# Attention scratch layouts in DRAM, group-major Q/K parts, and fewer, larger DMAs for operand loads and output stores

A Trainium2 kernel in raw Bass, reviewed for correctness before it was run.

## The reference

~~~python
import numpy as np
import jax
import jax.numpy as jnp
def _softmax(x, axis=-1):
    return jax.nn.softmax(x, axis=axis)
def _gelu(x):
    return jax.nn.gelu(x, approximate=True)
def _silu(x):
    return jax.nn.silu(x)
def _sigmoid(x):
    return jax.nn.sigmoid(x)
def _layernorm(x, axis=-1, eps=1e-05):
    m = jnp.mean(x, axis=axis, keepdims=True)
    v = jnp.var(x, axis=axis, keepdims=True)
    return (x - m) / jnp.sqrt(v + eps)
def _scatter_add(tgt, idx, src, axis=0):
    return tgt.at[idx].add(src)
def _segment_sum(src, seg, n):
    return jax.ops.segment_sum(src, seg, n)
kernel_name = 'mk_seq_preln_d1_jaxref_r8_77fbf1'
def setup_inputs(seed: int=0):
    np.random.seed(seed)
    _w = jnp.asarray
    def _L0_attn_setup():
        import jax, jax.numpy as jnp
        import numpy as np
        N_HEADS = 16
        key = jax.random.key(seed)
        ks = jax.random.split(key, 9)
        B, S, D = (2, 256, 256)
        s = 0.02
        return {'X': jax.random.normal(ks[0], (B, S, D), jnp.float32), 'Wq': jax.random.normal(ks[1], (D, D), jnp.float32) * s, 'bq': jax.random.normal(ks[2], (D,), jnp.float32) * s, 'Wk': jax.random.normal(ks[3], (D, D), jnp.float32) * s, 'bk': jax.random.normal(ks[4], (D,), jnp.float32) * s, 'Wv': jax.random.normal(ks[5], (D, D), jnp.float32) * s, 'bv': jax.random.normal(ks[6], (D,), jnp.float32) * s, 'Wo': jax.random.normal(ks[7], (D, D), jnp.float32) * s, 'bo': jax.random.normal(ks[8], (D,), jnp.float32) * s}
    _L0_attn_in = _L0_attn_setup()
    def _L0_ffn_setup():
        import jax, jax.numpy as jnp
        import numpy as np
        K_TOP = 2
        key = jax.random.key(seed)
        k0, k1, k2 = jax.random.split(key, 3)
        B, S, D, E, F = (4, 256, 256, 8, 256)
        x = jax.random.normal(k0, (B, S, D), dtype=jnp.float32)
        Wr = jax.random.normal(k1, (D, E), dtype=jnp.float32) * 0.02
        We = jax.random.normal(k2, (E, D, F), dtype=jnp.float32) * 0.02
        be = jnp.zeros((E, F), dtype=jnp.float32)
        return {'x': x, 'Wr': Wr, 'We': We, 'be': be}
    _L0_ffn_in = _L0_ffn_setup()
    _d = {'L0_attn_X': _L0_attn_in['X'], 'L0_attn_Wq': _L0_attn_in['Wq'], 'L0_attn_bq': _L0_attn_in['bq'], 'L0_attn_Wk': _L0_attn_in['Wk'], 'L0_attn_bk': _L0_attn_in['bk'], 'L0_attn_Wv': _L0_attn_in['Wv'], 'L0_attn_bv': _L0_attn_in['bv'], 'L0_attn_Wo': _L0_attn_in['Wo'], 'L0_attn_bo': _L0_attn_in['bo'], 'L0_ffn_Wr': _L0_ffn_in['Wr'], 'L0_ffn_We': _L0_ffn_in['We'], 'L0_ffn_be': _L0_ffn_in['be']}
    _x0 = _d['L0_attn_X']
    _d['L0_attn_X'] = jax.random.normal(jax.random.fold_in(jax.random.key(seed), 1), (1, 2048, 256), dtype=_x0.dtype)
    del _x0
    return _d
def reference(L0_attn_X, L0_attn_Wq, L0_attn_bq, L0_attn_Wk, L0_attn_bk, L0_attn_Wv, L0_attn_bv, L0_attn_Wo, L0_attn_bo, L0_ffn_Wr, L0_ffn_We, L0_ffn_be):
    def _L0_attn_ref(X, Wq, bq, Wk, bk, Wv, bv, Wo, bo):
        import jax, jax.numpy as jnp
        import numpy as np
        N_HEADS = 16
        B, S, D = X.shape
        H = N_HEADS
        d_head = D // H
        scale = jnp.asarray(1.0 / np.sqrt(np.sqrt(d_head)), X.dtype)
        Q = (X @ Wq.T + bq).reshape(B, S, H, d_head) * scale
        K = (X @ Wk.T + bk).reshape(B, S, H, d_head) * scale
        V = (X @ Wv.T + bv).reshape(B, S, H, d_head)
        scores = jnp.einsum('bqhd,bkhd->bhqk', Q, K)
        causal = jnp.tril(jnp.ones((S, S), bool))
        scores = jnp.where(causal[None, None], scores, -jnp.inf)
        attn = jax.nn.softmax(scores.astype(jnp.float32), axis=-1).astype(X.dtype)
        out = jnp.einsum('bhqk,bkhd->bqhd', attn, V).reshape(B, S, D)
        return out @ Wo.T + bo
    def _L0_ffn_ref(x, Wr, We, be):
        import jax, jax.numpy as jnp
        import numpy as np
        K_TOP = 2
        logits = jnp.einsum('bsd,de->bse', x, Wr)
        w, sel = jax.lax.top_k(logits, K_TOP)
        w = jax.nn.softmax(w, axis=-1)
        E = We.shape[0]
        gate = jnp.einsum('bsk,bske->bse', w, jax.nn.one_hot(sel, E, dtype=w.dtype))
        out = jnp.zeros(x.shape[:2] + (We.shape[2],), dtype=x.dtype)
        for e in range(E):
            out = out + gate[..., e:e + 1] * (jnp.einsum('bsd,df->bsf', x, We[e]) + be[e])
        return out
    x = L0_attn_X
    x = x + _L0_attn_ref(_layernorm(x, axis=-1), L0_attn_Wq, L0_attn_bq, L0_attn_Wk, L0_attn_bk, L0_attn_Wv, L0_attn_bv, L0_attn_Wo, L0_attn_bo)
    x = x + _L0_ffn_ref(_layernorm(x, axis=-1), L0_ffn_Wr, L0_ffn_We, L0_ffn_be)
    return x
_drawn_inputs = setup_inputs
def setup_inputs(seed=0):
    import zlib
    import numpy as np
    out = dict(_drawn_inputs(seed))
    spreads = {'L0_ffn_be': (0.0, 0.1)}
    factors = {'L0_attn_Wq': 8.0,
     'L0_attn_bq': 8.0,
     'L0_attn_Wk': 8.0,
     'L0_attn_bk': 8.0,
     'L0_attn_Wv': 4.347,
     'L0_attn_bv': 2.722}
    for name, (base, spread) in spreads.items():
        noise = np.random.default_rng([zlib.crc32(name.encode()), seed]).standard_normal(out[name].shape)
        drawn = base * np.exp(spread * noise) if base else spread * noise
        out[name] = jnp.asarray(drawn.astype(out[name].dtype))
    for name, factor in factors.items():
        out[name] = (out[name] * factor).astype(out[name].dtype)
    return out
~~~

## The kernel before

This version passed the check below.

Parts that the change does not touch are left out, as marked.

~~~python
from contextlib import ExitStack
import concourse.bass as bass
from concourse import mybir
from concourse.alu_op_type import AluOpType as ALU
F32 = mybir.dt.float32
BF16 = mybir.dt.bfloat16
U32 = mybir.dt.uint32
ACT = mybir.ActivationFunctionType
AX = mybir.AxisListType
P = 128
S = 2048
D = 256
H = 16
DH = D // H
E = 8
F = 256
EPS = 1e-5
NEG = -1e30
FC = D // P
NT = S // P
CW = 512
NC = S // CW
TC = CW // P
HG = 4
NG = H // HG
Q_PARTS = (0, 0, 0, 1, 1, 2)
K_PARTS = (0, 1, 2, 0, 1, 0)
TERMS = len(Q_PARTS)
SR = TERMS * DH
SX = SR + 3
VW = 32
M_RING = 3
M_LAG = 12
def max_stream():
    out = []
    for c in range(NC):
        blocks = [("max", c, t, j, kc) for t in range(TC) for j in range(HG) for kc in range(c + 1)]
        out += blocks[:M_LAG] + [("turn", (c - 1) % NC)] + blocks[M_LAG:]
    return out
STREAM = max_stream()
SN = len(STREAM)
M_END = [max(i for i, m in enumerate(STREAM) if m[0] == "max" and m[1] == c) for c in range(NC)]
LEAD = 92
# ... lines 44 to 50 left out
STEPS = [(c, kt) for c in range(NC) for kt in range(TC * (c + 1))]
SS = len(STEPS)
C_END = [max(s for s, (c, _) in enumerate(STEPS) if c == cc) for cc in range(NC)]
PV_LAG = 2
P_SLOTS = 4
DIAGS = NC * TC
# ... lines 57 to 61 left out
def body_stream():
# ... lines 63 to 66 left out
    for s in range(SS):
# ... lines 68 to 73 left out
        out.append(mine)
    return out
BODY = body_stream()
def stream_place(i, following):
    return SN - LEAD + i if following else i - LEAD
TURNS_BEFORE = sum(m[0] == "turn" for m in STREAM[1 + M_LAG:LEAD])
def turn_number(place):
    return 1 + TURNS_BEFORE + sum(m[0] == "turn" for m in (STREAM[LEAD:] + STREAM[:LEAD])[:place])
def build_program(nc, X, WqT, WkT, WvT, WoT, bq, bk, bv, bo, Wr, We, be, ident, trimask, out):
    ctx = ExitStack()
    with ctx:
        def sb(name, shape, dt=F32):
            return ctx.enter_context(nc.sbuf_tensor(name, shape, dt))
        def sem(name):
            return ctx.enter_context(nc.semaphore(name))
        qk_d = nc.dram_tensor("qk_parts", [2, 3, D, S], BF16, kind="Internal").ap()
        num_d = nc.dram_tensor("attn_num", [D, S], F32, kind="Internal").ap()
        den_d = nc.dram_tensor("attn_den", [H, S], F32, kind="Internal").ap()
        rden_d = nc.dram_tensor("attn_rden", [H, S], F32, kind="Internal").ap()
        x_sb = sb("x_sb", [P, NT, D])
        wq, wk, wv, wo = (sb(n, [P, FC, D]) for n in ("wq", "wk", "wv", "wo"))
        we_sb = sb("we_sb", [P, FC, E * F])
        wr_sb = sb("wr_sb", [P, FC, E])
        be_sb = sb("be_sb", [E, F])
        bv_sb = sb("bv_sb", [P, D])
        bo_sb = sb("bo_sb", [P, D])
        bqk = sb("bqk", [P, 2, FC])
        bqk_half = sb("bqk_half", [P, 2, FC])
        id_f = sb("id_f", [P, P])
        id_b = sb("id_b", [P, P], BF16)
        tri = sb("tri", [P, CW])
        iota = sb("iota", [P, E])
        ones = sb("ones", [3, CW], BF16)
        parts = sb("parts", [P, 2, 3, CW], BF16)
        V = sb("V", [P, NT, D])
        Vg = [sb(f"Vg{b}", [P, NT, HG, VW]) for b in range(2)]
        Qo = [sb(f"Qo{b}", [P, NC, HG, CW], BF16) for b in range(2)]
        Ko = [sb(f"Ko{b}", [P, HG, S], BF16) for b in range(2)]
        probs = sb("probs", [P, P_SLOTS, HG, CW])
        O_sb = sb("O_sb", [P, 2, CW])
        junk = sb("junk", [P, M_RING, CW], BF16)
        pm = sb("pm", [P, NC, HG * TC, NC])
        mx = sb("mx", [P, HG * TC])
        mr = sb("mr", [P, HG * TC])
# ... lines 118 to 126 left out
        den_c = sb("den_c", [P, H * S // P])
        rden_c = sb("rden_c", [P, H * S // P])
        lg = sb("lg", [P, TC, E])
        top = sb("top", [P, TC, 8])
# ... lines 131 to 135 left out
        gw = sb("gw", [P, TC, 2])
        g1 = sb("g1", [P, TC, E])
        g2 = sb("g2", [P, TC, E])
        gT = sb("gT", [E, CW])
        gates = sb("gates", [P, 2, TC, E])
        q1f = Qo[1][:, :, :, :].rearrange("p c j w -> p (c j w)").bitcast(F32)
        xT = Ko[1][:, :, :].rearrange("p j s -> p (j s)").bitcast(F32).rearrange("p (f s) -> p f s", f=FC)
        xh = q1f[:, 0:2 * TC * D].rearrange("p (b t d) -> p b t d", b=2, t=TC)
        qf = q1f[:, 2048:3072].rearrange("p (b w) -> p b w", b=2)
        r1 = q1f[:, 3072:4096].rearrange("p (b w) -> p b w", b=2)
        pr = probs[:, :, :, :].rearrange("p a j w -> p (a j w)")
        nm = pr[:, 0:2048].rearrange("p (b f w) -> p b f w", b=2, f=FC)
        rd = pr[:, 2048:4096].rearrange("p (b f w) -> p b f w", b=2, f=FC)
        at = pr[:, 4096:5120].rearrange("p (f w) -> p f w", f=FC)
        xh2 = pr[:, 5120:6144].rearrange("p (t d) -> p t d", t=TC)
        xT2 = pr[:, 6144:8192].rearrange("p (b f w) -> p b f w", b=2, f=FC)
        yb = V[:, 0:2 * TC, :].rearrange("p (b t) d -> p b t d", b=2)
        ST = [ctx.enter_context(nc.psum_tensor(f"ST{i}", [P, 2, CW], F32)) for i in range(2)]
        MB = [ctx.enter_context(nc.psum_tensor(f"MB{i}", [P, CW], F32)) for i in range(M_RING)]
        OB = ctx.enter_context(nc.psum_tensor("OB", [P, CW], F32))
        PB = [OB, MB[2]]
        ring4 = [ST[0][:, 0, :], ST[0][:, 1, :], ST[1][:, 0, :], ST[1][:, 1, :]]
        x_loaded = [sem(f"x_loaded{c}") for c in range(NC)]
        id_loaded, w_loaded, v_loaded, e_loaded = sem("id_loaded"), sem("w_loaded"), sem("v_loaded"), sem("e_loaded")
# ... lines 160 to 162 left out
        ln_step = sem("ln_step")
        xh_ready = sem("xh_ready")
        pro_ready, pro_done = sem("pro_ready"), sem("pro_done")
        bias_ready = sem("bias_ready")
        qf_ready, high_ready, rest_ready, mid_ready, low_ready = (
            sem(n) for n in ("qf_ready", "high_ready", "rest_ready", "mid_ready", "low_ready"))
        parts_stored = [sem(f"parts_stored{i}") for i in range(2)]
        vg_set, vg_ready = sem("vg_set"), sem("vg_ready")
        ones_ready, ones_placed = sem("ones_ready"), [sem(f"ones_placed{b}") for b in range(2)]
        xb_ready, iota_ready = sem("xb_ready"), sem("iota_ready")
        first_ops = [sem(f"first_ops{c}") for c in range(NC)]
        ops_loaded = [sem(f"ops_loaded{b}") for b in range(2)]
        m_ready, m_done = sem("m_ready"), sem("m_done")
        folded = sem("folded")
        mpost_step = sem("mpost_step")
# ... lines 178 to 181 left out
        o_out = sem("o_out")
        o_stored = [sem(f"o_stored{i}") for i in range(2)]
        den_loaded, rden_ready, rden_stored = sem("den_loaded"), sem("rden_ready"), sem("rden_stored")
        at_loaded = [sem(f"at_loaded{i}") for i in range(2)]
# ... lines 186 to 193 left out
        BANK_PARTS = {"T": 1, "QK": 2, "V": 2}
        M_AFTER = 6
# ... lines 196 to 212 left out
        PLAN = prologue_plan()
        DONE = [item for item, part in PLAN if part == BANK_PARTS.get(item[0], 1) - 1]
        PRO = [item for item in DONE if item[0] != "M"]
        M_CHUNK_START = [0] + [e + 1 for e in M_END[:-1]]
        block = ctx.enter_context(nc.Block())
        @block.sync
        def _(sp):
# ... lines 220 to 225 left out
            sp.dma_start(id_f[:, :], ident).then_inc(id_loaded, 16)
            sp.dma_start(wq[:, :, :], WqT.rearrange("(a p) n -> p a n", p=P)).then_inc(w_loaded, 16)
            sp.dma_start(wk[:, :, :], WkT.rearrange("(a p) n -> p a n", p=P)).then_inc(w_loaded, 16)
            load_x(1)
            for side, b in enumerate((bq, bk)):
                sp.dma_start(bqk[:, side, :], b.rearrange("(a p) -> p a", p=P),
                             allow_slow_non_contiguous=True).then_inc(w_loaded, 16)
            sp.dma_start(wv[:, :, :], WvT.rearrange("(a p) n -> p a n", p=P)).then_inc(v_loaded, 16)
            for c in range(2, NC):
                load_x(c)
            sp.dma_start(tri[:, :], trimask).then_inc(tri_loaded, 16)
            sp.dma_start(bv_sb[:, :], bv.partition_broadcast(P)).then_inc(biases_loaded, 16)
            sp.dma_start(bo_sb[:, :], bo.partition_broadcast(P)).then_inc(biases_loaded, 16)
            def store_parts(v, c, f, side):
                sp.wait_ge(low_ready, v + 1)
                dst = qk_d[side, :, P * f:P * (f + 1), CW * c:CW * (c + 1)].rearrange("a f q -> f a q")
                sp.dma_start(dst, parts[:, v % 2, :, :]).then_inc(parts_stored[v % 2], 16)
            def load_first(c):
                sp.wait_ge(parts_stored[0], 16 * (c + 1))
                sp.wait_ge(parts_stored[1], 16 * (c + 1))
                for n in range(TERMS):
                    rows = slice(DH * n, DH * (n + 1))
                    cols = slice(CW * c, CW * (c + 1))
                    sp.dma_start(Qo[0][rows, c, :, :], qk_d[0, Q_PARTS[n], 0:HG * DH, cols]
                                 .rearrange("(j d) q -> d j q", d=DH)).then_inc(first_ops[c], 16)
                    sp.dma_start(Ko[0][rows, :, cols], qk_d[1, K_PARTS[n], 0:HG * DH, cols]
                                 .rearrange("(j d) q -> d j q", d=DH)).then_inc(first_ops[c], 16)
            def load_group(b, row):
                for n in range(TERMS):
                    rows = slice(DH * n, DH * (n + 1))
                    for c in range(NC):
                        src = qk_d[0, Q_PARTS[n], bass.ds(row, HG * DH), CW * c:CW * (c + 1)]
                        sp.dma_start(Qo[b][rows, c, :, :], src.rearrange("(j d) q -> d j q", d=DH))\
                          .then_inc(ops_loaded[b], 16)
                    src = qk_d[1, K_PARTS[n], bass.ds(row, HG * DH), :]
                    sp.dma_start(Ko[b][rows, :, :], src.rearrange("(j d) q -> d j q", d=DH))\
                      .then_inc(ops_loaded[b], 16)
            def place_row(b, c, slot, m_seen):
                sp.wait_ge(m_done, m_seen)
                for n in range(3):
                    sp.dma_start(Qo[b][SR + n:SR + n + 1, c, :, :], mT[HG * TC * n:HG * TC * (n + 1), slot, :])\
                      .then_inc(mrow[slot], 16)
            def place_ones(b):
                sp.wait_ge(ones_ready, 1)
                sp.dma_start(Ko[b][SR:SX, :, :].rearrange("p j (r w) -> p (j r) w", w=CW),
                             ones[:, :].unsqueeze(1).broadcast_to([3, HG * NC, CW])).then_inc(ones_placed[b], 16)
            v = 0
            place_ones(0)
            for item in DONE:
                if item[0] == "QK":
                    _, c, f, side = item
                    store_parts(v, c, f, side)
                    if f == 0 and side == 1:
                        load_first(c)
                    v += 1
# ... lines 281 to 283 left out
            sp.dma_start(wo[:, :, :], WoT.rearrange("(a p) n -> p a n", p=P)).then_inc(e_loaded, 16)
            sp.dma_start(wr_sb[:, :, :], Wr.rearrange("(a p) e -> p a e", p=P)).then_inc(e_loaded, 16)
            for e in range(E):
                sp.dma_start(we_sb[:, :, F * e:F * (e + 1)], We[e].rearrange("(a p) f -> p a f", p=P))\
                  .then_inc(e_loaded, 16)
            sp.dma_start(be_sb[:, :], be).then_inc(e_loaded, 16)
            sp.wait_ge(parts_stored[0], 16 * 2 * NC)
            sp.wait_ge(parts_stored[1], 16 * 2 * NC)
            sp.wait_ge(st_ready, 1)
            place_ones(1)
            with sp.Fori(0, NG // 2) as it:
                for u in range(2):
                    m_base = LEAD + SN * (2 * it + u)
                    sp.wait_ge(st_ready, (2 * it + u) * (2 * SS) + 1)
                    sp.sem_inc(sp_passed, 1)
                    load_group(1 - u, (2 * it + 1) * (HG * DH) if u == 0 else (1 - it) * (2 * HG * DH))
                    for s in range(SS):
                        for i, following in BODY[s]:
                            if STREAM[i][0] == "turn":
                                c = STREAM[i][1]
                                b = 1 - u if following and i > M_LAG else u
                                place_row(b, c, (c + 1) % 2, m_base + (stream_place(i, following) + 1))
                        for c in range(NC):
                            if s == min(C_END[c] + PV_LAG + 1, SS - 1):
                                sp.wait_ge(o_out, (2 * it + u) * NC + (c + 2))
                                for j in range(HG):
                                    cols = slice(CW * c, CW * (c + 1))
                                    head = it * (2 * HG) + (u * HG + j)
                                    sp.dma_start(num_d[bass.ds(head * DH, DH), cols],
                                                 O_sb[32 * j:32 * j + DH, c % 2, :]).then_inc(o_stored[c % 2], 16)
                                    sp.dma_start(den_d[bass.ds(head, 1), cols],
                                                 O_sb[32 * j + DH:32 * j + DH + 1, c % 2, :])\
                                      .then_inc(o_stored[c % 2], 16)
            for i in range(2):
                sp.wait_ge(o_stored[i], 16 + 16 * 2 * HG * (NG * NC // 2))
            flat = "h (a w) -> (h a) w"
            sp.dma_start(den_c[:, :], den_d.rearrange(flat, w=H * S // P)).then_inc(den_loaded, 16)
            def load_num(c):
                for f in range(FC):
                    sp.dma_start(nm[:, c % 2, f, :], num_d[P * f:P * (f + 1), CW * c:CW * (c + 1)])\
                      .then_inc(at_loaded[c % 2], 16)
            def load_rden(c):
                for f in range(FC):
                    hs = P // DH
                    src = rden_d[hs * f:hs * (f + 1), CW * c:CW * (c + 1)]
                    sp.dma_start(rd[:, c % 2, f, :], src.unsqueeze(1).broadcast_to([hs, DH, CW]))\
                      .then_inc(at_loaded[c % 2], 16)
            sp.wait_ge(pv_done, P_SLOTS + NG * SS)
            load_num(0)
            load_num(1)
            sp.wait_ge(rden_ready, 1)
            sp.dma_start(rden_d.rearrange(flat, w=H * S // P), rden_c[:, :]).then_inc(rden_stored, 16)
            sp.wait_ge(rden_stored, 16)
            load_rden(0)
            load_rden(1)
            ov = out.rearrange("(n p) d -> n p d", p=P)
            for c in range(NC):
                if c + 2 < NC:
                    sp.wait_ge(at_ready, c + 1)
# ... lines 343 to 347 left out
            for i in range(2):
                sp.wait_ge(y_stored[i], 16 * NT // 2)
        @block.tensor
        def _(pe):
            def stream_entry(i, b, n, turn):
# ... lines 353 to 356 left out
                if m[0] == "turn":
                    if not (isinstance(turn, int) and turn == 0):
                        pe.wait_ge(mparts_ready, turn)
                    slot = (m[1] + 1) % 2
                    nc.tensor.transpose(bank[0:5 * HG * TC, 0:P // 2].bitcast(BF16),
                                        mparts[:, slot, :, :].rearrange("p a m -> p (a m)"), id_b[:, :])\
                      .then_inc(m_ready, 1)
                    return
                _, c, t, j, kc = m
                w = m_width(m)
                nc.tensor.matmul(bank[:, 0:w], Qo[b][0:SR, c, j, P * t:P * (t + 1)],
                                 Ko[b][0:SR, j, CW * kc:CW * kc + w], start=True, stop=True).then_inc(m_ready, 1)
            def pro_bank(n, item, part):
                if n >= 4 and part == 0:
                    pe.wait_ge(pro_done, n - 3)
                bank = ring4[n % 4]
                if item[0] == "T":
                    _, c, f = item
                    if f == 0:
                        pe.wait_ge(xh_ready, c + 1)
                    for t in range(TC):
                        last = nc.tensor.transpose(bank[:, P * t:P * (t + 1)], xh[:, c % 2, t, P * f:P * (f + 1)],
                                                   id_f[:, :])
                elif item[0] == "QK":
                    _, c, f, side = item
                    if part == 0:
                        pe.wait_ge(pro_done, 1 + PRO.index(("T", c, 1)))
                    last = nc.tensor.matmul(bank, (wq, wk)[side][:, part, P * f:P * (f + 1)],
                                            xT[:, part, CW * c:CW * (c + 1)], start=(part == 0), stop=(part == 1))
                else:
                    if n == PRO.index(("V", 0)) and part == 0:
                        pe.wait_ge(v_loaded, 16)
                    if part == 0:
                        pe.wait_ge(pro_done, 1 + PRO.index(("T", 2 * item[1] // TC, 1)))
                    kt = 2 * item[1] + part
                    for a in range(FC):
# ... lines 393 to 399 left out
            for item, part in PLAN:
                if item[0] != "M":
                    if item == ("QK", 0, 0, 0) and part == 0:
                        pe.wait_ge(w_loaded, 64)
                    pro_bank(n, item, part)
                    n += part == BANK_PARTS[item[0]] - 1
                    continue
                i = item[1]
                if i == 0:
                    pe.wait_ge(consts_ready, 2)
                if i in M_CHUNK_START:
                    pe.wait_ge(first_ops[M_CHUNK_START.index(i)], 16 * 2 * TERMS)
                stream_entry(i, 0, i, turns)
                turns += STREAM[i][0] == "turn"
            pe.wait_ge(pro_done, len(PRO))
            with pe.Fori(0, NG // 2) as it:
                for u in range(2):
                    g = 2 * it + u
                    m_base = LEAD + SN * g
                    def scores(s, j, u=u, g=g, it=it):
                        c, kt = STEPS[s]
                        w = CW - step_off(s)
                        if kt == 0 and j == 0:
                            slot = (c + 1) % 2
                            pe.wait_ge(mrow[slot], 48 * (2 * g + (c // 2 + 1)))
                        p = j // 2
                        if j % 2 == 0:
                            pe.wait_ge(exp_done, g * (2 * SS) + (2 * s + p + 1))
                        ins = nc.tensor.matmul(ST[p][:, j % 2, 0:w], Ko[u][0:SX, j, P * kt:P * (kt + 1)],
                                               Qo[u][0:SX, c, j, CW - w:CW], start=True, stop=True)
                        if j % 2:
                            ins.then_inc(st_ready, 1)
                    def values(s, u=u, g=g, it=it):
                        c, kt = STEPS[s]
                        w = CW - step_off(s)
                        if kt == 0:
                            pe.wait_ge(o_out, g * NC + (c + 1))
                        if diag(s) is None:
                            pe.wait_ge(exp_done, g * (2 * SS) + (2 * s + 2 + 2))
                        else:
                            pe.wait_ge(mask_done, g * DIAGS + (TC * c + diag(s) + 1))
                        for j in range(HG):
                            last = nc.tensor.matmul(
                                OB[32 * j:32 * j + VW, CW - w:CW], Vg[u][:, kt, j, :],
                                probs[:, s % P_SLOTS, j, 0:w], start=(kt == 0), stop=(kt == TC * (c + 1) - 1),
# ... lines 445 to 448 left out
                    for s in range(SS):
                        between = [[] for _ in range(HG + 1)]
                        for k, entry in enumerate(BODY[s]):
                            between[(2 * k + 1) * (HG + 1) // (2 * len(BODY[s]))].append(entry)
                        for j in range(HG + 1):
                            if j < HG:
                                scores(s, j)
                            elif s >= PV_LAG:
                                values(s - PV_LAG)
                            for i, following in between[j]:
                                if following and i == 0:
                                    pe.wait_ge(ops_loaded[1 - u], (it + 1) * (16 * TERMS * (NC + 1)))
                                place = stream_place(i, following)
                                stream_entry(i, 1 - u if following else u, m_base + place,
                                             NC * g + turn_number(place))
                    for s in range(SS - PV_LAG, SS):
                        values(s)
            pe.wait_ge(e_loaded, 16 * (3 + E))
            def project(c):
                pe.wait_ge(at_ready, c + 1)
                for h in range(2):
                    if c == 0:
                        if h == 0:
                            pe.wait_ge(o_out, NG * NC + 1)
                        else:
                            pe.wait_ge(m_done, LEAD + SN * NG)
                    else:
                        pe.wait_ge(yb_ready, 2 * (c - 1) + h + 1)
# ... lines 477 to 482 left out
            def turn(c):
                pe.wait_ge(xh2_ready, c + 1)
                for f in range(FC):
                    if c == 0:
                        pe.wait_ge(m_done, LEAD + SN * NG)
                    elif f == 0:
                        pe.wait_ge(lg_read, c)
# ... lines 490 to 500 left out
            def experts(c, t):
                for e2 in range(E // 2):
# ... lines 503 to 505 left out
                    elif n == 0:
                        pe.wait_ge(exp_done, 2 + NG * SS * 2)
                    for a in range(FC):
                        last = nc.tensor.matmul(ring4[n % 4], xT2[:, c % 2, a, P * t:P * (t + 1)],
# ... lines 510 to 541 left out
        def _(act):
            act.sem_inc(exp_done, 2)
            act.sem_inc(o_out, 1)
            act.wait_ge(w_loaded, 64)
            nc.scalar.activation(bqk_half[:, :, :], bqk[:, :, :], ACT.Copy, scale=0.5).then_inc(bias_ready, 1)
            act.wait_ge(bias_ready, 1)
            v = 0
            pending = None
            def middle(v):
                act.wait_ge(rest_ready, v + 1)
                nc.scalar.activation(parts[:, v % 2, 1, :], r1[:, v % 2, :], ACT.Copy).then_inc(mid_ready, 1)
            for n, item in enumerate(PRO):
                act.wait_ge(pro_ready, n + 1)
                bank = ring4[n % 4]
                if item[0] == "T":
                    _, c, f = item
                    nc.scalar.activation(xT[:, f, CW * c:CW * (c + 1)], bank, ACT.Copy).then_inc(pro_done, 1)
                elif item[0] == "V":
                    kt = 2 * item[1]
                    nc.scalar.activation(V[:, kt:kt + 2, :].rearrange("p t d -> p (t d)"), bank, ACT.Copy)\
                      .then_inc(pro_done, 1)
                else:
                    _, c, f, side = item
                    if v >= 2:
                        act.wait_ge(rest_ready, v - 1)
                        act.wait_ge(parts_stored[v % 2], 16 * (v // 2))
                    nc.scalar.activation(qf[:, v % 2, :], bank, ACT.Identity, bias=bqk_half[:, side, f:f + 1],
                                         scale=0.5).then_inc(pro_done, 1)
                    act.wait_ge(pro_done, n + 1)
                    nc.scalar.activation(parts[:, v % 2, 0, :], qf[:, v % 2, :], ACT.Copy).then_inc(high_ready, 1)
                    if v % 2:
                        middle(v - 1)
                        middle(v)
                    v += 1
            with act.Fori(0, NG // 2) as it:
                for u in range(2):
                    g = 2 * it + u
                    def read_out(c, g=g):
                        act.wait_ge(pv_done, P_SLOTS + g * SS + (C_END[c] + 1))
                        act.wait_ge(o_stored[c % 2], 16 + (2 * g + c // 2) * (16 * 2 * HG))
                        nc.scalar.activation(O_sb[:, c % 2, :], OB[:, :], ACT.Copy).then_inc(o_out, 1)
                    for s in range(SS):
                        w = CW - step_off(s)
                        for p in range(2):
                            act.wait_ge(st_ready, g * (2 * SS) + (2 * s + p + 1))
                            if p == 0:
                                act.wait_ge(pv_done, g * SS + (s + 1))
                            nc.scalar.activation(probs[:, s % P_SLOTS, 2 * p:2 * p + 2, 0:w], ST[p][:, :, 0:w], ACT.Exp)\
                              .then_inc(exp_done, 1)
                        for c in range(NC - 1):
# ... lines 592 to 594 left out
            for c in range(NC):
                for f in range(FC):
                    act.wait_ge(xt2_psum, 2 * c + f + 1)
                    if c >= 2 and f == 0:
                        act.wait_ge(ex_ready, (c - 1) * TC * (E // 2))
                    nc.scalar.activation(xT2[:, c % 2, f, :], MB[f][:, :], ACT.Copy).then_inc(xt2_ready, 1)
                act.wait_ge(gd_ready, c + 1)
                nc.scalar.activation(ge[:, :], gd[:, :], ACT.Exp).then_inc(ge_ready, 1)
                act.wait_ge(gt_psum, c + 1)
                if c >= 1:
                    act.wait_ge(gb_ready, 2 * c)
                nc.scalar.activation(gT[:, :], MB[1][0:E, :], ACT.Copy).then_inc(gt_ready, 1)
        @block.vector
        def _(dve):
            steps = [0]
            def link(ins):
                steps[0] += 1
                ins.then_inc(ln_step, 1)
                dve.wait_ge(ln_step, steps[0])
            def moments(n, tile):
# ... lines 615 to 641 left out
            def stream_entry(i, n, mrow_seen):
                m = STREAM[i]
                bank = MB[i % M_RING]
                dve.wait_ge(m_ready, n + 1)
                if m[0] == "turn":
                    slot = (m[1] + 1) % 2
                    if mrow_seen is not None:
                        dve.wait_ge(mrow[slot], mrow_seen)
                    nc.vector.tensor_copy(mT[:, slot, :], bank[0:3 * HG * TC, 0:P // 2].bitcast(BF16))\
                      .then_inc(m_done, 1)
# ... lines 652 to 657 left out
                else:
# ... lines 659 to 661 left out
                    nc.vector.tensor_tensor_reduce(
                        out=junk[:, i % M_RING, 0:w], in0=bank[:, 0:w], in1=tri[:, CW - w:CW], scale=1.0, scalar=NEG,
                        op0=ALU.add, op1=ALU.max, accum_out=pm[:, c, TC * j + t, kc:kc + 1]).then_inc(m_done, 1)
            def fold(c, n):
                dve.wait_ge(m_done, n + 1)
                nc.vector.tensor_reduce(mr[:, :], pm[:, c, :, :], AX.X, ALU.max, negate=True).then_inc(folded, 1)
            def x_moments(c):
                dve.wait_ge(x_loaded[c], 16)
                moments(c, lambda t: x_sb[:, TC * c + t, :])
            x_moments(0)
            for c in range(NC):
# ... lines 673 to 676 left out
                if c >= 2:
                    dve.wait_ge(pro_ready, 1 + PRO.index(("T", c - 2, 1)))
                scale(c, lambda t: x_sb[:, TC * c + t, :], lambda t: xh[:, c % 2, t, :], xh_ready)
            dve.wait_ge(id_loaded, 16)
# ... lines 681 to 684 left out
            for i in range(LEAD):
                stream_entry(i, i, None)
                if i in M_END:
                    fold(M_END.index(i), i)
            with dve.Fori(0, NG // 2) as it:
                for u in range(2):
                    g = 2 * it + u
                    m_base = LEAD + SN * g
                    for s in range(SS):
                        for i, following in BODY[s]:
                            seen = None
                            if STREAM[i][0] == "turn":
                                c = STREAM[i][1]
                                uses = {2: 1, 3: 1, 0: 2, 1: 2}[c]
                                seen = 48 * (2 * g + uses)
                            stream_entry(i, m_base + stream_place(i, following), seen)
                            if i in M_END:
                                fold(M_END.index(i), m_base + stream_place(i, following))
            dve.wait_ge(den_loaded, 16)
            nc.vector.reciprocal(rden_c[:, :], den_c[:, :]).then_inc(rden_ready, 1)
            def attn(c):
                dve.wait_ge(at_loaded[c % 2], 16 * 2 * FC * (c // 2 + 1))
                if c >= 1:
                    dve.wait_ge(wo_ready, 2 * c)
                nc.vector.tensor_tensor(at[:, :, :], nm[:, c % 2, :, :], rd[:, c % 2, :, :], ALU.mult)\
                  .then_inc(at_ready, 1)
            def residual(c):
                for h in range(2):
                    dve.wait_ge(wo_ready, 2 * c + h + 1)
                    rows = x_sb[:, TC * c + 2 * h:TC * c + 2 * h + 2, :].rearrange("p t d -> p (t d)")
                    nc.vector.tensor_tensor(rows, PB[h][:, :], rows, ALU.add).then_inc(x1_ready, 1)
                dve.wait_ge(x1_ready, 2 * (c + 1))
                if c >= 1:
# ... lines 718 to 755 left out
            def combine(c, t):
                y = yb[:, c % 2, t, :]
                for e2 in range(E // 2):
                    n = (TC * c + t) * (E // 2) + e2
                    dve.wait_ge(ex_ready, n + 1)
                    for h in range(2):
# ... lines 762 to 767 left out
                        else:
                            ins.then_inc(ex_done, 1)
                            dve.wait_ge(ex_done, n + 1)
            attn(0)
# ... lines 772 to 789 left out
        def _(pool):
            steps = [0]
            def link(ins):
                steps[0] += 1
                ins.then_inc(vg_set, 1)
                pool.wait_ge(vg_set, steps[0])
            def split_maxima(c, number):
                split = mparts[:, (c + 1) % 2, :, :]
                pool.wait_ge(folded, number)
                pool.sem_inc(pool_passed, 1)
                def step(k, ins):
                    ins.then_inc(mpost_step, 1)
                    pool.wait_ge(mpost_step, (number - 1) * 3 + k)
                    pool.sem_inc(pool_passed, 1)
# ... lines 804 to 817 left out
            def place_values(b, col):
# ... lines 819 to 821 left out
                pool.sem_inc(pool_passed, 1)
                nc.gpsimd.tensor_tensor(Vg[b][:, :, :, 0:DH], src, bias, ALU.add).then_inc(vg_ready, 1)
            link(nc.gpsimd.memset(neg_half[:, :], -0.5))
            for b in range(2):
# ... lines 826 to 835 left out
            for item in DONE:
# ... lines 837 to 839 left out
                elif item == ("V", NT // 2 - 1):
                    pool.wait_ge(biases_loaded, 32)
                    pool.wait_ge(pro_done, 1 + PRO.index(item))
                    place_values(0, 0)
                elif item[0] == "M" and item[1] in M_END:
# ... lines 845 to 867 left out
            for c in range(NC):
                rows = x_sb[:, TC * c:TC * (c + 1), :]
                nc.gpsimd.tensor_tensor(rows, rows, bo_sb[:, :].unsqueeze(1).broadcast_to([P, TC, D]), ALU.add)\
                    .then_inc(xb_ready, 1)
                if c == 0:
# ... lines 873 to 876 left out
def kernel(L0_attn_X, L0_attn_Wq, L0_attn_bq, L0_attn_Wk, L0_attn_bk, L0_attn_Wv, L0_attn_bv, L0_attn_Wo, L0_attn_bo,
           L0_ffn_Wr, L0_ffn_We, L0_ffn_be):
    import numpy as np
    import concourse.bacc as bacc
    from concourse.bass_utils import run_bass_kernel_spmd
    def lay(a):
        return np.ascontiguousarray(a)
    arrays = {
        "X": lay(np.asarray(L0_attn_X).reshape(S, D)),
        "WqT": lay(np.asarray(L0_attn_Wq).T), "WkT": lay(np.asarray(L0_attn_Wk).T),
        "WvT": lay(np.asarray(L0_attn_Wv).T), "WoT": lay(np.asarray(L0_attn_Wo).T),
        "bq": lay(L0_attn_bq), "bk": lay(L0_attn_bk), "bv": lay(L0_attn_bv), "bo": lay(L0_attn_bo),
        "Wr": lay(L0_ffn_Wr), "We": lay(L0_ffn_We), "be": lay(L0_ffn_be),
        "ident": np.eye(P, dtype=np.float32),
        "trimask": np.where(np.arange(CW)[None, :] - (CW - P) <= np.arange(P)[:, None], 0.0, NEG).astype(np.float32),
    }
    nc = bacc.Bacc("TRN2", target_bir_lowering=False, num_devices=1)
    args, feed = {}, {}
    for name, a in arrays.items():
        feed["in_" + name] = a
        args[name] = nc.dram_tensor("in_" + name, a.shape, mybir.dt.from_np(a.dtype), kind="ExternalInput").ap()
    shape, dtype = (S, D), np.dtype("float32")
    out = nc.dram_tensor("out_y", shape, mybir.dt.from_np(dtype), kind="ExternalOutput").ap()
    build_program(nc, out=out, **args)
    r = run_bass_kernel_spmd(nc, [feed], core_ids=[0])
    return r.results[0]["out_y"].reshape(1, S, D)
~~~

## The change

The change lays the DRAM scratch out in the order in which the attention loop reads it, so that many small strided DMAs become a few large ones. The host permutes the Q and K weight columns and biases to (group, d, head). Each half of a 128-row block of parts is then one group, and `qk_d` holds contiguous `[DH, HG*CW]` blocks per group, chunk and part. `Ko` becomes chunk-major, and `RUNS` replaces the six Q/K term pairs by three runs. The attention sums leave in one 128-partition store per chunk into `o_d`, from which numerators and denominators are read back.

~~~diff
--- before.py
+++ after.py
@@ -22,11 +22,11 @@
 NC = S // CW
 TC = CW // P
 HG = 4
 NG = H // HG
-Q_PARTS = (0, 0, 0, 1, 1, 2)
-K_PARTS = (0, 1, 2, 0, 1, 0)
-TERMS = len(Q_PARTS)
+PARTS = 3
+RUNS = [(0, 3, 0), (1, 2, 3), (2, 1, 5)]
+TERMS = sum(copies for _, copies, _ in RUNS)
 SR = TERMS * DH
 SX = SR + 3
 VW = 32
 M_RING = 3
@@ -85,12 +85,11 @@
         def sb(name, shape, dt=F32):
             return ctx.enter_context(nc.sbuf_tensor(name, shape, dt))
         def sem(name):
             return ctx.enter_context(nc.semaphore(name))
-        qk_d = nc.dram_tensor("qk_parts", [2, 3, D, S], BF16, kind="Internal").ap()
-        num_d = nc.dram_tensor("attn_num", [D, S], F32, kind="Internal").ap()
-        den_d = nc.dram_tensor("attn_den", [H, S], F32, kind="Internal").ap()
-        rden_d = nc.dram_tensor("attn_rden", [H, S], F32, kind="Internal").ap()
+        qk_d = nc.dram_tensor("qk_parts", [2, NG, NC, PARTS, DH, HG * CW], BF16, kind="Internal").ap()
+        o_d = nc.dram_tensor("attn_sums", [NC, H, VW, CW], F32, kind="Internal").ap()
+        rden_d = nc.dram_tensor("attn_rden", [NC, H, CW], F32, kind="Internal").ap()
         x_sb = sb("x_sb", [P, NT, D])
         wq, wk, wv, wo = (sb(n, [P, FC, D]) for n in ("wq", "wk", "wv", "wo"))
         we_sb = sb("we_sb", [P, FC, E * F])
         wr_sb = sb("wr_sb", [P, FC, E])
@@ -107,9 +106,9 @@
         parts = sb("parts", [P, 2, 3, CW], BF16)
         V = sb("V", [P, NT, D])
         Vg = [sb(f"Vg{b}", [P, NT, HG, VW]) for b in range(2)]
         Qo = [sb(f"Qo{b}", [P, NC, HG, CW], BF16) for b in range(2)]
-        Ko = [sb(f"Ko{b}", [P, HG, S], BF16) for b in range(2)]
+        Ko = [sb(f"Ko{b}", [P, NC, HG, CW], BF16) for b in range(2)]
         probs = sb("probs", [P, P_SLOTS, HG, CW])
         O_sb = sb("O_sb", [P, 2, CW])
         junk = sb("junk", [P, M_RING, CW], BF16)
         pm = sb("pm", [P, NC, HG * TC, NC])
@@ -138,9 +137,9 @@
         g2 = sb("g2", [P, TC, E])
         gT = sb("gT", [E, CW])
         gates = sb("gates", [P, 2, TC, E])
         q1f = Qo[1][:, :, :, :].rearrange("p c j w -> p (c j w)").bitcast(F32)
-        xT = Ko[1][:, :, :].rearrange("p j s -> p (j s)").bitcast(F32).rearrange("p (f s) -> p f s", f=FC)
+        xT = Ko[1][:, :, :, :].rearrange("p c j w -> p (c j w)").bitcast(F32).rearrange("p (f s) -> p f s", f=FC)
         xh = q1f[:, 0:2 * TC * D].rearrange("p (b t d) -> p b t d", b=2, t=TC)
         qf = q1f[:, 2048:3072].rearrange("p (b w) -> p b w", b=2)
         r1 = q1f[:, 3072:4096].rearrange("p (b w) -> p b w", b=2)
         pr = probs[:, :, :, :].rearrange("p a j w -> p (a j w)")
@@ -165,9 +164,9 @@
         pro_ready, pro_done = sem("pro_ready"), sem("pro_done")
         bias_ready = sem("bias_ready")
         qf_ready, high_ready, rest_ready, mid_ready, low_ready = (
             sem(n) for n in ("qf_ready", "high_ready", "rest_ready", "mid_ready", "low_ready"))
-        parts_stored = [sem(f"parts_stored{i}") for i in range(2)]
+        parts_stored = [[sem(f"parts_stored{i}{half}") for half in range(2)] for i in range(2)]
         vg_set, vg_ready = sem("vg_set"), sem("vg_ready")
         ones_ready, ones_placed = sem("ones_ready"), [sem(f"ones_placed{b}") for b in range(2)]
         xb_ready, iota_ready = sem("xb_ready"), sem("iota_ready")
         first_ops = [sem(f"first_ops{c}") for c in range(NC)]
@@ -237,38 +236,38 @@
             sp.dma_start(bv_sb[:, :], bv.partition_broadcast(P)).then_inc(biases_loaded, 16)
             sp.dma_start(bo_sb[:, :], bo.partition_broadcast(P)).then_inc(biases_loaded, 16)
             def store_parts(v, c, f, side):
                 sp.wait_ge(low_ready, v + 1)
-                dst = qk_d[side, :, P * f:P * (f + 1), CW * c:CW * (c + 1)].rearrange("a f q -> f a q")
-                sp.dma_start(dst, parts[:, v % 2, :, :]).then_inc(parts_stored[v % 2], 16)
+                for half in range(2):
+                    dst = qk_d[side, 2 * f + half, c].rearrange("a d (j q) -> (d j) a q", q=CW)
+                    sp.dma_start(dst, parts[P // 2 * half:P // 2 * (half + 1), v % 2, :, :])\
+                      .then_inc(parts_stored[v % 2][half], 16)
             def load_first(c):
-                sp.wait_ge(parts_stored[0], 16 * (c + 1))
-                sp.wait_ge(parts_stored[1], 16 * (c + 1))
-                for n in range(TERMS):
-                    rows = slice(DH * n, DH * (n + 1))
-                    cols = slice(CW * c, CW * (c + 1))
-                    sp.dma_start(Qo[0][rows, c, :, :], qk_d[0, Q_PARTS[n], 0:HG * DH, cols]
-                                 .rearrange("(j d) q -> d j q", d=DH)).then_inc(first_ops[c], 16)
-                    sp.dma_start(Ko[0][rows, :, cols], qk_d[1, K_PARTS[n], 0:HG * DH, cols]
-                                 .rearrange("(j d) q -> d j q", d=DH)).then_inc(first_ops[c], 16)
-            def load_group(b, row):
-                for n in range(TERMS):
-                    rows = slice(DH * n, DH * (n + 1))
-                    for c in range(NC):
-                        src = qk_d[0, Q_PARTS[n], bass.ds(row, HG * DH), CW * c:CW * (c + 1)]
-                        sp.dma_start(Qo[b][rows, c, :, :], src.rearrange("(j d) q -> d j q", d=DH))\
+                for slot in range(2):
+                    sp.wait_ge(parts_stored[slot][0], 16 * (c + 1))
+                for part, copies, block_ in RUNS:
+                    rows = slice(DH * block_, DH * (block_ + copies))
+                    sp.dma_start(Qo[0][rows, c, :, :], qk_d[0, 0, c, part].unsqueeze(0)
+                                 .broadcast_to([copies, DH, HG * CW])).then_inc(first_ops[c], 16)
+                    sp.dma_start(Ko[0][rows, c, :, :], qk_d[1, 0, c, 0:copies]).then_inc(first_ops[c], 16)
+            def load_group(b, group):
+                for part, copies, block_ in RUNS:
+                    rows = slice(DH * block_, DH * (block_ + copies))
+                    for copy in range(copies):
+                        at_ = DH * (block_ + copy)
+                        sp.dma_start(Qo[b][at_:at_ + DH, :, :, :],
+                                     qk_d[0, bass.ds(group, 1), :, part].rearrange("g c d q -> d (g c) q"))\
                           .then_inc(ops_loaded[b], 16)
-                    src = qk_d[1, K_PARTS[n], bass.ds(row, HG * DH), :]
-                    sp.dma_start(Ko[b][rows, :, :], src.rearrange("(j d) q -> d j q", d=DH))\
-                      .then_inc(ops_loaded[b], 16)
+                    sp.dma_start(Ko[b][rows, :, :, :], qk_d[1, bass.ds(group, 1), :, 0:copies]
+                                 .rearrange("g c a d q -> (a d) (g c) q")).then_inc(ops_loaded[b], 16)
             def place_row(b, c, slot, m_seen):
                 sp.wait_ge(m_done, m_seen)
                 for n in range(3):
                     sp.dma_start(Qo[b][SR + n:SR + n + 1, c, :, :], mT[HG * TC * n:HG * TC * (n + 1), slot, :])\
                       .then_inc(mrow[slot], 16)
             def place_ones(b):
                 sp.wait_ge(ones_ready, 1)
-                sp.dma_start(Ko[b][SR:SX, :, :].rearrange("p j (r w) -> p (j r) w", w=CW),
+                sp.dma_start(Ko[b][SR:SX, :, :, :].rearrange("p c j w -> p (c j) w"),
                              ones[:, :].unsqueeze(1).broadcast_to([3, HG * NC, CW])).then_inc(ones_placed[b], 16)
             v = 0
             place_ones(0)
             for item in DONE:
@@ -286,18 +285,19 @@
             for e in range(E):
                 sp.dma_start(we_sb[:, :, F * e:F * (e + 1)], We[e].rearrange("(a p) f -> p a f", p=P))\
                   .then_inc(e_loaded, 16)
             sp.dma_start(be_sb[:, :], be).then_inc(e_loaded, 16)
-            sp.wait_ge(parts_stored[0], 16 * 2 * NC)
-            sp.wait_ge(parts_stored[1], 16 * 2 * NC)
+            for slot in range(2):
+                for half in range(2):
+                    sp.wait_ge(parts_stored[slot][half], 16 * 2 * NC)
             sp.wait_ge(st_ready, 1)
             place_ones(1)
             with sp.Fori(0, NG // 2) as it:
                 for u in range(2):
                     m_base = LEAD + SN * (2 * it + u)
                     sp.wait_ge(st_ready, (2 * it + u) * (2 * SS) + 1)
                     sp.sem_inc(sp_passed, 1)
-                    load_group(1 - u, (2 * it + 1) * (HG * DH) if u == 0 else (1 - it) * (2 * HG * DH))
+                    load_group(1 - u, 2 * it + 1 if u == 0 else (1 - it) * 2)
                     for s in range(SS):
                         for i, following in BODY[s]:
                             if STREAM[i][0] == "turn":
                                 c = STREAM[i][1]
@@ -305,36 +305,34 @@
                                 place_row(b, c, (c + 1) % 2, m_base + (stream_place(i, following) + 1))
                         for c in range(NC):
                             if s == min(C_END[c] + PV_LAG + 1, SS - 1):
                                 sp.wait_ge(o_out, (2 * it + u) * NC + (c + 2))
-                                for j in range(HG):
-                                    cols = slice(CW * c, CW * (c + 1))
-                                    head = it * (2 * HG) + (u * HG + j)
-                                    sp.dma_start(num_d[bass.ds(head * DH, DH), cols],
-                                                 O_sb[32 * j:32 * j + DH, c % 2, :]).then_inc(o_stored[c % 2], 16)
-                                    sp.dma_start(den_d[bass.ds(head, 1), cols],
-                                                 O_sb[32 * j + DH:32 * j + DH + 1, c % 2, :])\
-                                      .then_inc(o_stored[c % 2], 16)
+                                sp.dma_start(o_d[c, bass.ds(it * (2 * HG) + u * HG, HG), :, :]
+                                             .rearrange("h d q -> (h d) q"), O_sb[:, c % 2, :])\
+                                  .then_inc(o_stored[c % 2], 16)
             for i in range(2):
-                sp.wait_ge(o_stored[i], 16 + 16 * 2 * HG * (NG * NC // 2))
-            flat = "h (a w) -> (h a) w"
-            sp.dma_start(den_c[:, :], den_d.rearrange(flat, w=H * S // P)).then_inc(den_loaded, 16)
+                sp.wait_ge(o_stored[i], 16 + 16 * (NG * NC // 2))
+            for c in range(NC):
+                sp.dma_start(den_c[:, CW * H // P * c:CW * H // P * (c + 1)],
+                             o_d[c, :, DH, :].rearrange("h (a w) -> h a w", w=CW * H // P)).then_inc(den_loaded, 16)
+            hs = P // DH
             def load_num(c):
                 for f in range(FC):
-                    sp.dma_start(nm[:, c % 2, f, :], num_d[P * f:P * (f + 1), CW * c:CW * (c + 1)])\
+                    sp.dma_start(nm[:, c % 2, f, :], o_d[c, hs * f:hs * (f + 1), 0:DH, :])\
                       .then_inc(at_loaded[c % 2], 16)
             def load_rden(c):
                 for f in range(FC):
-                    hs = P // DH
-                    src = rden_d[hs * f:hs * (f + 1), CW * c:CW * (c + 1)]
+                    src = rden_d[c, hs * f:hs * (f + 1), :]
                     sp.dma_start(rd[:, c % 2, f, :], src.unsqueeze(1).broadcast_to([hs, DH, CW]))\
                       .then_inc(at_loaded[c % 2], 16)
             sp.wait_ge(pv_done, P_SLOTS + NG * SS)
             load_num(0)
             load_num(1)
             sp.wait_ge(rden_ready, 1)
-            sp.dma_start(rden_d.rearrange(flat, w=H * S // P), rden_c[:, :]).then_inc(rden_stored, 16)
-            sp.wait_ge(rden_stored, 16)
+            for c in range(NC):
+                sp.dma_start(rden_d[c].rearrange("h (a w) -> (h a) w", w=CW * H // P),
+                             rden_c[:, CW * H // P * c:CW * H // P * (c + 1)]).then_inc(rden_stored, 16)
+            sp.wait_ge(rden_stored, 16 * NC)
             load_rden(0)
             load_rden(1)
             ov = out.rearrange("(n p) d -> n p d", p=P)
             for c in range(NC):
@@ -364,9 +362,9 @@
                     return
                 _, c, t, j, kc = m
                 w = m_width(m)
                 nc.tensor.matmul(bank[:, 0:w], Qo[b][0:SR, c, j, P * t:P * (t + 1)],
-                                 Ko[b][0:SR, j, CW * kc:CW * kc + w], start=True, stop=True).then_inc(m_ready, 1)
+                                 Ko[b][0:SR, kc, j, 0:w], start=True, stop=True).then_inc(m_ready, 1)
             def pro_bank(n, item, part):
                 if n >= 4 and part == 0:
                     pe.wait_ge(pro_done, n - 3)
                 bank = ring4[n % 4]
@@ -407,9 +405,9 @@
                 i = item[1]
                 if i == 0:
                     pe.wait_ge(consts_ready, 2)
                 if i in M_CHUNK_START:
-                    pe.wait_ge(first_ops[M_CHUNK_START.index(i)], 16 * 2 * TERMS)
+                    pe.wait_ge(first_ops[M_CHUNK_START.index(i)], 16 * 2 * len(RUNS))
                 stream_entry(i, 0, i, turns)
                 turns += STREAM[i][0] == "turn"
             pe.wait_ge(pro_done, len(PRO))
             with pe.Fori(0, NG // 2) as it:
@@ -424,9 +422,9 @@
                             pe.wait_ge(mrow[slot], 48 * (2 * g + (c // 2 + 1)))
                         p = j // 2
                         if j % 2 == 0:
                             pe.wait_ge(exp_done, g * (2 * SS) + (2 * s + p + 1))
-                        ins = nc.tensor.matmul(ST[p][:, j % 2, 0:w], Ko[u][0:SX, j, P * kt:P * (kt + 1)],
+                        ins = nc.tensor.matmul(ST[p][:, j % 2, 0:w], Ko[u][0:SX, kt // TC, j, P * (kt % TC):P * (kt % TC + 1)],
                                                Qo[u][0:SX, c, j, CW - w:CW], start=True, stop=True)
                         if j % 2:
                             ins.then_inc(st_ready, 1)
                     def values(s, u=u, g=g, it=it):
@@ -456,9 +454,9 @@
                             elif s >= PV_LAG:
                                 values(s - PV_LAG)
                             for i, following in between[j]:
                                 if following and i == 0:
-                                    pe.wait_ge(ops_loaded[1 - u], (it + 1) * (16 * TERMS * (NC + 1)))
+                                    pe.wait_ge(ops_loaded[1 - u], (it + 1) * (16 * (TERMS + len(RUNS))))
                                 place = stream_place(i, following)
                                 stream_entry(i, 1 - u if following else u, m_base + place,
                                              NC * g + turn_number(place))
                     for s in range(SS - PV_LAG, SS):
@@ -563,9 +561,10 @@
                 else:
                     _, c, f, side = item
                     if v >= 2:
                         act.wait_ge(rest_ready, v - 1)
-                        act.wait_ge(parts_stored[v % 2], 16 * (v // 2))
+                        for half in range(2):
+                            act.wait_ge(parts_stored[v % 2][half], 16 * (v // 2))
                     nc.scalar.activation(qf[:, v % 2, :], bank, ACT.Identity, bias=bqk_half[:, side, f:f + 1],
                                          scale=0.5).then_inc(pro_done, 1)
                     act.wait_ge(pro_done, n + 1)
                     nc.scalar.activation(parts[:, v % 2, 0, :], qf[:, v % 2, :], ACT.Copy).then_inc(high_ready, 1)
@@ -577,9 +576,9 @@
                 for u in range(2):
                     g = 2 * it + u
                     def read_out(c, g=g):
                         act.wait_ge(pv_done, P_SLOTS + g * SS + (C_END[c] + 1))
-                        act.wait_ge(o_stored[c % 2], 16 + (2 * g + c // 2) * (16 * 2 * HG))
+                        act.wait_ge(o_stored[c % 2], 16 + (2 * g + c // 2) * 16)
                         nc.scalar.activation(O_sb[:, c % 2, :], OB[:, :], ACT.Copy).then_inc(o_out, 1)
                     for s in range(SS):
                         w = CW - step_off(s)
                         for p in range(2):
@@ -699,9 +698,9 @@
                                 seen = 48 * (2 * g + uses)
                             stream_entry(i, m_base + stream_place(i, following), seen)
                             if i in M_END:
                                 fold(M_END.index(i), m_base + stream_place(i, following))
-            dve.wait_ge(den_loaded, 16)
+            dve.wait_ge(den_loaded, 16 * NC)
             nc.vector.reciprocal(rden_c[:, :], den_c[:, :]).then_inc(rden_ready, 1)
             def attn(c):
                 dve.wait_ge(at_loaded[c % 2], 16 * 2 * FC * (c // 2 + 1))
                 if c >= 1:
@@ -880,13 +879,16 @@
     import concourse.bacc as bacc
     from concourse.bass_utils import run_bass_kernel_spmd
     def lay(a):
         return np.ascontiguousarray(a)
+    def by_group(a):
+        a = np.asarray(a)
+        return lay(np.swapaxes(a.reshape(a.shape[:-1] + (NG, HG, DH)), -1, -2).reshape(a.shape))
     arrays = {
         "X": lay(np.asarray(L0_attn_X).reshape(S, D)),
-        "WqT": lay(np.asarray(L0_attn_Wq).T), "WkT": lay(np.asarray(L0_attn_Wk).T),
+        "WqT": by_group(np.asarray(L0_attn_Wq).T), "WkT": by_group(np.asarray(L0_attn_Wk).T),
         "WvT": lay(np.asarray(L0_attn_Wv).T), "WoT": lay(np.asarray(L0_attn_Wo).T),
-        "bq": lay(L0_attn_bq), "bk": lay(L0_attn_bk), "bv": lay(L0_attn_bv), "bo": lay(L0_attn_bo),
+        "bq": by_group(L0_attn_bq), "bk": by_group(L0_attn_bk), "bv": lay(L0_attn_bv), "bo": lay(L0_attn_bo),
         "Wr": lay(L0_ffn_Wr), "We": lay(L0_ffn_We), "be": lay(L0_ffn_be),
         "ident": np.eye(P, dtype=np.float32),
         "trimask": np.where(np.arange(CW)[None, :] - (CW - P) <= np.arange(P)[:, None], 0.0, NEG).astype(np.float32),
     }
~~~

## The check

The check is the build for the chip, then a run in the instruction-level simulator with its race detector on. The run must end, and the outputs must be finite and agree with the reference within bounds. The ways it can end:

A. it passes
B. a data race: two accesses to the same memory (SBUF, PSUM or DRAM) that nothing orders, a PSUM bank conflict among them
C. a semaphore race: a wait that different increments can meet, or an increment or clear that is not ordered with a wait and can change what the wait sees
D. deadlock or hang: instructions wait on each other for ever, whether the build finds the cycle, the simulator stops, or the run times out
E. NaN or inf turns up in an output or on the way
F. wrong values: finite, but they differ from the reference by more than the check allows
G. a read of memory that was never written or still holds another tile's data, or an access out of bounds
H. the build refuses the kernel: no space, an operand or instruction that the hardware rules do not allow, or a check of the builder such as low-precision accumulation
I. the chip stops the program with an error

## The review, before the run

**Term pairing.** `RUNS = [(0, 3, 0), (1, 2, 3), (2, 1, 5)]` puts Q part 0 in blocks 0-2 against K parts 0,1,2. Q part 1 goes in blocks 3-4 against K 0,1, and Q part 2 in block 5 against K 0. These are the six old pairs in the same order, and `TERMS` stays 6, so SR=96 and SX=99 hold.

**Host permutation against the store.** `by_group` sends column g*64+j*16+d to g*64+d*4+j. Row block f therefore holds groups 2f and 2f+1, 64 rows each.
- The store view `"a d (j q) -> (d j) a q"` merges d (stride 2048) with j (4×512), giving `[64, 3, 512]`. This matches `parts[P // 2 * half:...]`.
- bq and bk get the same permutation; V and Wo stay in natural order, and so do their readers.

**parts_stored.** There are now four semaphores.
- Before refilling slot v%2, ACT waits for both halves at `16 * (v // 2)`, exactly the earlier stores of that slot. Only one store per semaphore is ever in flight.
- `load_first(c)` waits for half 0 only, at 16*(c+1). It reads only group 0, which half 0 writes; half 1 writes the disjoint group 1. The count relies on the f=0 items coming first, as the old wait also did.
- The final wait `16 * 2 * NC` = 128 equals 8 stores × 16 on each of the four.

**first_ops.** Two DMAs × 3 runs × 16 = 96, against `16 * 2 * len(RUNS)` = 96.

**ops_loaded.** Six Q DMAs plus three K DMAs = 9, against `(it + 1) * (16 * (TERMS + len(RUNS)))`. The group arguments 2·it+1 and (1−it)·2 are the old rows divided by 64: 1, 2, 3, 0. Reuse of buffer 1-u is still guarded by `sp.wait_ge(st_ready, ...)`, after in-order PE reads.

**DMA shapes.** Several pairs differ in shape but agree in element order.
- Q first load: `[3(0),16,2048]` into `[48,4,512]`.
- Q group load: `[16,4,2048]` into `[16,4,4,512]`.
- K group load: `(a d) (g c) q` into the chunk-major rows. The g stride 393216 is 4×98304, so the merge is legal.

Each pair reduces to three dimensions. The old `rd` broadcast and `place_row` already used unequal shapes. The leading zero-stride dimension only reduces the engines used, by the Trainium skill's "DMA: Bandwidth & Descriptors".

**Ko readers.** The maxima use `Ko[b][0:SR, kc, j, 0:w]`, and the scores use `kt // TC` and `P * (kt % TC)`. Both address the same columns as before. `xT` aliases the same 8192 bf16 per partition, and `place_ones` covers 16×512 on rows 96-98.

**o_d and o_stored.** One store per (group, chunk) covers all 128 partitions of `O_sb`.
- Before read_out(g,c), slot c%2 has had 2g+c//2 stores. The wait is `16 + (2 * g + c // 2) * 16`.
- The final wait is 16+16·8, with the unchanged initial credit.
- Rows 17-31 of each head come from Vg columns that the PE and ACT already processed. They are stored but never read back.
- Head index it·8+u·4, plus 4, is at most 16.

**Denominators.** Each chunk gives `[16,8,64]` into `den_c[:, 64c:64c+64]`, so the partition is h·8+a. `rden_d[c]` is written back with the same mapping. The waits are `16 * NC` for both `den_loaded` and `rden_stored`, with four DMAs each.

**Numerators.** `o_d[c, 8f:8f+8, 0:DH, :]` gives row head·16+d, which matches `rd` and Wo. Every part of `o_d`, `rden_d` and `qk_d` is written before it is read.

**Numerics.** Columns are only permuted, so every product and sum is the same. No PSUM bank or pool changes.

**Least trusted.** M_CHUNK_START[3] is 99 and LEAD is 92, so the prologue never waits on `first_ops[3]`. What orders chunk 3 for group 0 is not visible in the excerpt. The old version passed with that structure and the issue order is unchanged. A left-out wait still using `16 * 2 * TERMS` would hang, but the visible waits were all converted.

A 86%, B 4%, C 1%, D 4%, E 1%, F 1%, G 1%, H 2%, I 0%

Forecast: A

## The result

The version failed with a semaphore race.

~~~text
SemaphoreRace: The program ends on core 0 but no engine of the core is ordered after these semaphore increments. Wait for each on core 0 before the program ends (a plain Pool drain also waits for Pool's own DMAs):
  semaphore $137 first_ops3: SP (I-119) (incremented it to 16), SP (I-120) (incremented it to 32), SP (I-121) (incremented it to 48), 2 more, and last SP (I-124) (incremented it to 96)
~~~

## The repair

A later version passed the same check. Against the failing version:

~~~diff
--- before.py
+++ after.py
@@ -403,18 +403,21 @@
                     n += part == BANK_PARTS[item[0]] - 1
                     continue
                 i = item[1]
                 if i == 0:
                     pe.wait_ge(consts_ready, 2)
                 if i in M_CHUNK_START:
                     pe.wait_ge(first_ops[M_CHUNK_START.index(i)], 16 * 2 * len(RUNS))
                 stream_entry(i, 0, i, turns)
                 turns += STREAM[i][0] == "turn"
+            for c in range(NC):
+                if M_CHUNK_START[c] >= LEAD:
+                    pe.wait_ge(first_ops[c], 16 * 2 * len(RUNS))
             pe.wait_ge(pro_done, len(PRO))
             with pe.Fori(0, NG // 2) as it:
                 for u in range(2):
                     g = 2 * it + u
                     m_base = LEAD + SN * g
                     def scores(s, j, u=u, g=g, it=it):
                         c, kt = STEPS[s]
                         w = CW - step_off(s)
                         if kt == 0 and j == 0:
~~~

## Why

**The increments.** `load_first(c)` issues two DMAs for each of the three `RUNS`, and each does `.then_inc(first_ops[c], 16)`. That is 6 × 16 = 96 per chunk. The message shows the same count for chunk 3: SP I-119 to I-124 is six instructions, and the last one takes `first_ops3` to 96.

**The missing waiter.** The only printed wait on these semaphores is in the PE prologue: `if i in M_CHUNK_START: pe.wait_ge(first_ops[M_CHUNK_START.index(i)], 16 * 2 * len(RUNS))`.
- `STREAM` holds 16(c+1) maxima and one turn per chunk, so the chunks have 17, 33, 49 and 65 entries.
- `M_CHUNK_START` is therefore 0, 17, 50, 99.
- The prologue handles entries below `LEAD = 92`, as `for i in range(LEAD)` on DVE and `stream_place` show.
- Entries 0, 17 and 50 fall in the prologue and entry 99 does not. It runs inside `pe.Fori`, where the PE waits on `ops_loaded` only for `following and i == 0`.

So no engine ever waits on `first_ops[3]`. At the end of the program nothing is ordered after its increments, and that is what the tool reports.

**Why the earlier version passed.** Its wait sat in the same place and also skipped chunk 3, so some indirect path must have satisfied the checker. The code suggests one.
- The count `16 * (c + 1)` in `load_first` fits only if the f=0 stores come first. In that case, stores issued on SP after `load_first(3)` are waited for by ACT through `parts_stored`, and the PE waits for ACT through `pro_done`.
- The old loads had a slowest dimension of 16 on both sides. By the Trainium skill's "DMA: Bandwidth & Descriptors" they would use all 16 engines, and a later completion write on an engine lands after that engine's earlier writes.
- The new loads put 3 or 2 copies outermost on the source side for the first two runs. If the instruction carries those dimensions as written, four of the six DMAs use 3 or 2 engines, and the issuing sequencer posts the rest of each increment itself. A later DMA's completion need not cover increments posted that way.

This fits the loads of the first two runs. The message also counts the third run's two loads, I-124 among them, whose slowest dimension above 1 is 16; the account does not explain those, and no run isolates it. The change also split each parts store into two halves. The evidence does not settle which of the two edits removed the old path, nor what rule the checker applies.

**The repair.** The new loop after the prologue adds `pe.wait_ge(first_ops[c], 16 * 2 * len(RUNS))` where `M_CHUNK_START[c] >= LEAD`. Only c = 3 meets that condition, and 96 equals the full count. The PE now waits for all six DMAs before `pe.Fori`, and so before entry 99 reads `Qo[0]` for chunk 3.

This is a direct wait on the loads' own semaphore at their reader, so the reads are ordered after all six loads whether or not something else already ordered them. The repair has this one hunk, and no DMA layout was changed back, so the new layouts pass the check once the wait is there.

It is not settled whether the chunk 3 operand reads were already ordered in some other way. The printed message names only the increments and no access to `Qo` or `Ko`.

## On a chip

The evidence does not show harm on a chip. If the later parts stores use all 16 engines, the strongly ordered completion writes described in the Trainium skill's "DMA: Bandwidth & Descriptors" suggest that chunk 3's data would have landed before the PE reads it. That rests on an issue order partly in left-out lines, and without it the PE could read stale `Qo` and `Ko`.

## The review in hindsight

The review found the spot and then let it go: "M_CHUNK_START[3] is 99 and LEAD is 92, so the prologue never waits on `first_ops[3]`." It closed this with "The old version passed with that structure and the issue order is unchanged", and gave C 1%.

The assumption was that whatever had covered chunk 3 before still did. The structure was the same, but the DMAs were not: `load_first` and `store_parts` were both rewritten. The review itself noted that "The leading zero-stride dimension only reduces the engines used", and treated that as harmless. The engine count also decides who posts the semaphore increments and what a later completion implies.

The line "Two DMAs × 3 runs × 16 = 96, against `16 * 2 * len(RUNS)` = 96" compared amounts but did not ask, for each c, whether that wait executes. In the printed code c = 3 has increments and no wait. The earlier version passed with the same gap, so the gap alone did not decide the result, but with the DMAs reshaped nothing in the printed code showed that chunk 3 was still covered. Left-out lines could have held such a wait, so certainty was not available, but 1% was too low.

## What to carry to other kernels

For an array of semaphores that DMAs increment, check for every index that some engine is really ordered after the full count, most simply by a wait that it executes; matching the amounts is not enough. A wait placed inside a partial loop can skip the last index. When a change reshapes DMAs, do not carry over an ordering that only a later DMA supplied. For a DMA issued from SP or ACT, the slowest dimensions above size 1 on its two sides set how many engines it uses and who posts its increments, so give each load a direct wait at its reader.
